# A change to a kernel

A Trainium2 kernel in raw Bass. Each change is traced through the code before it is run; then its result is given, and at the end why.

## The inputs

From the reference program:

~~~python
kernel_name = 'mk_conv_attn_hybrid_d4_conv_nchw128_r4_ca248a'
~~~

The reference program's inputs, by name, type and shape:

~~~text
x: float32 [16, 32, 16, 16]
L0_conv_A: float32 [16, 16]
L0_conv_Bm: float32 [16, 64]
L0_conv_Cm: float32 [64, 16]
L0_conv_D: float32 [64]
L0_conv_W_in: float32 [64, 32]
L0_conv_b_in: float32 [64]
L0_conv_W_out: float32 [32, 64]
L0_conv_b_out: float32 [32]
L0_conv_gamma: float32 [32]
L0_conv_beta: float32 [32]
L1_conv_w1: float32 [16, 32]
L1_conv_b1: float32 [16]
L1_conv_a1: float32 []
L1_conv_w2: float32 [16, 32]
L1_conv_b2: float32 [16]
L1_conv_a2: float32 []
L1_conv_wa: float32 [32, 32]
L1_conv_ba: float32 [32]
L1_conv_aa: float32 []
L2_attn_wq: float32 [32, 32]
L2_attn_wk: float32 [32, 32]
L2_attn_wv: float32 [32, 32]
L2_attn_wo: float32 [32, 32]
L2_attn_lora_A_q: float32 [8, 32]
L2_attn_lora_B_q: float32 [32, 8]
L2_attn_lora_A_k: float32 [8, 32]
L2_attn_lora_B_k: float32 [32, 8]
L2_attn_lora_A_v: float32 [8, 32]
L2_attn_lora_B_v: float32 [32, 8]
L2_ffn_W: float32 [32, 32]
L2_ffn_V: float32 [32, 32]
L2_ffn_gamma: float32 [32]
L2_ffn_beta: float32 [32]
L3_attn_fwd_in_proj: float32 [32, 164]
L3_attn_fwd_conv_w: float32 [96, 4]
L3_attn_fwd_conv_b: float32 [96]
L3_attn_fwd_A_log: float32 [4]
L3_attn_fwd_dt_bias: float32 [4]
L3_attn_fwd_D: float32 [4]
L3_attn_fwd_norm_w: float32 [64]
L3_attn_fwd_out_proj: float32 [64, 32]
L3_attn_bwd_in_proj: float32 [32, 164]
L3_attn_bwd_conv_w: float32 [96, 4]
L3_attn_bwd_conv_b: float32 [96]
L3_attn_bwd_A_log: float32 [4]
L3_attn_bwd_dt_bias: float32 [4]
L3_attn_bwd_D: float32 [4]
L3_attn_bwd_norm_w: float32 [64]
L3_attn_bwd_out_proj: float32 [64, 32]
L3_ffn_ffn_w1: float32 [33, 19, 32, 128]
L3_ffn_ffn_b1: float32 [33, 19, 128]
L3_ffn_ffn_w2: float32 [33, 19, 128, 32]
L3_ffn_ffn_b2: float32 [33, 19, 32]
L3_ffn_wq: float32 [33, 19, 32, 32]
L3_ffn_wk: float32 [33, 19, 32, 32]
L3_ffn_wv: float32 [33, 19, 32, 32]
L3_ffn_wo: float32 [33, 19, 32, 32]
L3_ffn_attn_mask: bool [33, 19]
L3_ffn_ffn_mask: bool [33, 19]
~~~

## The kernel

This version passes the check below. Parts that the changes do not touch are left out, as marked.

~~~python
from contextlib import ExitStack
import numpy as np
import concourse.bass as bass
from concourse import mybir
ALU = mybir.AluOpType
ACT = mybir.ActivationFunctionType
F32 = mybir.dt.float32
BF16 = mybir.dt.bfloat16
U32 = mybir.dt.uint32
I32 = mybir.dt.int32
AX = mybir.AxisListType.X
P = 128
B, C, T = 16, 32, 256
G = P // C
J = B // G
N = J * T
HALF = N // 2
TT = T // P
HEADS = 4
HD = C // HEADS
E2 = 2 * C
NS = 16
PH = E2 // HEADS
K = 4
UNROLL = 16
NB, NOPS, HID = 33, 19, 128
EPS = 1e-5
MASKED = -1e30
WEIGHTS = [
    ("ident", P), ("avg_c", P), ("block", P), ("eps", 1), ("zero", 1), ("one", 1),
# ... lines 31 to 45 left out
COL = {}
NW = 0
# ... lines 48 to 50 left out
CONSTS = [("identb", P), ("zeros", P), ("mask_above", P), ("mask_below", P), ("zeros2", P),
          ("sel_rows", 2 * G * P), ("sel_cols", 2 * G * HEADS)]
CCOL = {}
NC = 0
# ... lines 55 to 57 left out
def hybrid_block(nc, x, weights, consts, w1, b1, w2, b2, wq, wk, wv, wo, attn_mask, ffn_mask, out, upto=99, dump=None):
    with ExitStack() as ctx:
        def sb(name, shape, dt=F32):
            return ctx.enter_context(nc.sbuf_tensor(name, shape, dt))
        class Signals(dict):
            def __missing__(self, what):
                self[what] = ctx.enter_context(nc.semaphore("s_" + what.replace(" ", "_")))
                return self[what]
        s = Signals()
        class Chain:
            def __init__(self, eng, sem):
                self.eng, self.sem, self.n = eng, sem, 0
            def __call__(self, ins):
                self.n += 1
                ins.then_inc(self.sem, 1)
                self.eng.wait_ge(self.sem, self.n)
        ps = ctx.enter_context(nc.psum_tensor("ps", [P, 8, HALF], F32))
        wsb = sb("wsb", [P, NW])
        csb = sb("csb", [P, NC], BF16)
        def W(name, rows=P):
            at, w = COL[name]
            return wsb[0:rows, at:at + w]
        def CB(name, rows=P):
            at, w = CCOL[name]
            return csb[0:rows, at:at + w]
        def CB_pair(first, second):
            assert CCOL[first][0] + CCOL[first][1] == CCOL[second][0]
            return csb[:, CCOL[first][0]:CCOL[second][0] + CCOL[second][1]]
        def banks(a, b):
            return ps[:, a:b, :].rearrange("p a b -> p (a b)")
        X = sb("X", [P, N])
        xc = sb("xc", [P, N])
        sq = sb("sq", [P, N])
        xn = sb("xn", [P, N])
# ... lines 92 to 102 left out
        prob = sb("prob", [P, 2, 3 * HALF])
        oat = sb("oat", [P, N])
        lora = sb("lora", [P, 3, P])
        den = sb("den", [P, N])
# ... lines 107 to 109 left out
            def __init__(self):
                self.at = 0
            def __call__(self, *dims):
                n = int(np.prod(dims))
                v = arena[:, self.at:self.at + n]
                self.at += n
                assert self.at <= 29696
                names = " ".join("abcd"[:len(dims)])
                if len(dims) == 1:
                    return v
                return v.rearrange(f"p ({names}) -> p {names}", **dict(zip("abcd", dims)))
        at = Arena()
# ... lines 122 to 126 left out
        at = Arena()
# ... lines 128 to 135 left out
        nm = sb("nm", [P, 2, P], BF16)
        fst = sb("fst", [P, 8])
        at = Arena()
# ... lines 139 to 161 left out
        def halves(t):
            return [t[:, h * HALF:(h + 1) * HALF] for h in range(2)]
        def norm_tensor(pe, n):
            for h in range(2):
                pe.wait_ge(s["X ready"], n + 1)
                nc.tensor.matmul(ps[:, h, :], W("avg_c"), halves(X)[h], start=True, stop=True).then_inc(s["mean"], 1)
            for h in range(2):
                pe.wait_ge(s["squares"], 2 * n + h + 1)
                nc.tensor.matmul(ps[:, 2 + h, :], W("avg_c"), halves(sq)[h], start=True, stop=True).then_inc(s["variance"], 1)
        def norm_vector(dve, n):
            for h in range(2):
                dve.wait_ge(s["mean"], 2 * n + h + 1)
                nc.vector.tensor_tensor(halves(xc)[h], halves(X)[h], ps[:, h, :], ALU.subtract).then_inc(s["centred"], 1)
            for h in range(2):
                dve.wait_ge(s["sigma"], 2 * n + h + 1)
                nc.vector.reciprocal(halves(sq)[h], halves(sq)[h]).then_inc(s["1/sigma"], 1)
            for h in range(2):
                dve.wait_ge(s["1/sigma"], 2 * n + h + 1)
                nc.vector.tensor_tensor(halves(xn)[h], halves(xc)[h], halves(sq)[h], ALU.mult).then_inc(s["normalised"], 1)
        def norm_scalar(act, n):
            for h in range(2):
                act.wait_ge(s["centred"], 2 * n + h + 1)
                nc.scalar.activation(halves(sq)[h], halves(xc)[h], ACT.Square).then_inc(s["squares"], 1)
            for h in range(2):
                act.wait_ge(s["variance"], 2 * n + h + 1)
                nc.scalar.activation(halves(sq)[h], ps[:, 2 + h, :], ACT.Sqrt, bias=W("eps")).then_inc(s["sigma"], 1)
        def recur_tensor(pe, n, wt, states):
            for tc in range(TT):
                with pe.Fori(0, P // UNROLL) as turn:
                    t0 = turn * UNROLL
                    for k in range(UNROLL):
                        pe.wait_ge(s["state"], t0 + (n * T + tc * P + k + 1))
                        nc.tensor.matmul(ps[:, tc, :].rearrange("p (j t) -> p j t", j=J)[:, :, bass.ds(t0 + k, 1)],
                                         wt, states[:, :, bass.ds(t0 + (tc * P + k), 1)],
                                         start=False, stop=True, skip_group_check=True).then_inc(s["pre-state"], 1)
        def recur_scalar(act, n, func, states):
            for tc in range(TT):
                with act.Fori(0, P // UNROLL) as turn:
                    t0 = turn * UNROLL
                    for k in range(UNROLL):
                        act.wait_ge(s["pre-state"], t0 + (n * T + tc * P + k + 1))
                        nc.scalar.activation(states[:, :, bass.ds(t0 + (tc * P + k + 1), 1)],
                                             ps[:, tc, :].rearrange("p (j t) -> p j t", j=J)[:, :, bass.ds(t0 + k, 1)],
                                             func).then_inc(s["state"], 1)
        def dve_y(dve, d, quarter):
            dve.wait_ge(s["M products"], 3 * B * d + 12 * (quarter + 1))
            if quarter == 0 and d == 1:
                dve.wait_ge(s["M rows turned"], 1)
            src = ps[:, 6 + quarter % 2, :].rearrange("p (g a e) -> p a g e", g=G, a=TT)
            nc.vector.tensor_copy(yt[:, quarter * TT:(quarter + 1) * TT, :, :], src).then_inc(s["M y"], 1)
        at = Arena()
        w1z = at(G, HID)
        wbd = at(4, P)
# ... lines 215 to 223 left out
        op_at = sb("op_at", [1, 8], U32)
        masks = sb("masks", [1, 2, NB * NOPS], I32)
        either = at(NB * NOPS)[0:1].bitcast(I32)
        rnm = sb("rnm", [J * TT * G, 2, P], BF16)
        def routed(name, eng, attention, feed_forward, picked):
            count = [eng.alloc_register(f"n_{what}") for what in ("pick", "attention", "ffn")]
            for r in count:
                eng.reg_mov(r, 0)
            op, any_, use_a, use_f = (eng.alloc_register(r) for r in ("op", "any_mask", "attention_mask", "ffn_mask"))
            eng.wait_ge(s["op picked"], 1)
            eng.reg_load(op, op_at[0:1, 0:1])
            with eng.Fori(0, NB) as block_i:
                at_op = nc.s_assert_within(block_i * NOPS + eng.snap(op), 0, NB * NOPS - 1)
                eng.reg_load(any_, either[0:1, bass.ds(at_op, 1)])
                with eng.If_ne(any_, 0):
                    eng.reg_load(use_a, masks[0:1, 0, bass.ds(at_op, 1)])
                    eng.reg_load(use_f, masks[0:1, 1, bass.ds(at_op, 1)])
                    o = nc.s_assert_within(eng.snap(op), 0, NOPS - 1)
                    with eng.If_ne(use_a, 0):
                        attention(block_i, o, eng.snap(count[1]))
                        eng.reg_add(count[1], count[1], 1)
                    eng.reg_add(count[0], count[0], 1)
                    with eng.If_ne(use_f, 0):
                        feed_forward(block_i, o, eng.snap(count[2]))
                        eng.reg_add(count[2], count[2], 1)
                    picked(eng.snap(count[0]))
                    eng.wait_ge(s["op picked"], eng.snap(count[0]) + 1)
                    eng.sem_inc(s[name + " saw the pick"], 1)
                    eng.reg_load(op, op_at[0:1, 0:1])
        M_BLOCKS = (((0, 0), (0, 1), (1, 1)), ((0, 0), (1, 0), (1, 1)))
        block = ctx.enter_context(nc.Block())
        @block.sync
        def _(sp):
            sp.dma_start(Xj, xr).then_inc(s["x loaded"], 16)
            sp.dma_start(wsb[:], weights).then_inc(s["weights loaded"], 16)
            sp.dma_start(csb[:], consts).then_inc(s["consts loaded"], 16)
            if upto >= 4:
                sp.wait_ge(s["M weights"], 1)
                sp.wait_ge(s["normalised"], 8)
                for i in range(K):
                    for g in range(G):
                        sp.dma_start(xs[C * i:C * i + C, :, g, K - 1 - i:K - 1 - i + T],
                                     xn[C * g:C * g + C, :].rearrange("p (j t) -> p j t", j=J)).then_inc(s["M stack"], 16)
            if upto < 99:
                sp.wait_ge(s["stage done"], 1)
                if dump == "X":
                    sp.dma_start(out.rearrange("(j g) c h w -> (g c) j (h w)", g=G), Xj).then_inc(s["stored"], 16)
                sp.wait_ge(s["stored"], 16)
                return
            sp.dma_start(masks[:, 0, :], attn_mask.rearrange("(a n) o -> a (n o)", a=1)).then_inc(s["masks loaded"], 16)
            sp.dma_start(masks[:, 1, :], ffn_mask.rearrange("(a n) o -> a (n o)", a=1)).then_inc(s["masks loaded"], 16)
            sp.wait_ge(s["R cleared"], 1)
            def attention(i, op, n):
                for m, w in enumerate((wq, wk, wv, wo)):
                    for g in range(G):
                        sp.dma_start(wbd[C * g:C * g + C, m, C * g:C * g + C],
                                     w[bass.ds(i, 1), bass.ds(op, 1), :, :].rearrange("a b c d -> (a b c) d"))\
                            .then_inc(s["R attention weights"], 16)
            def feed_forward(i, op, n):
                at = (bass.ds(i, 1), bass.ds(op, 1))
                for g in range(G):
                    sp.dma_start(w1z[C * g:C * g + C, g, :], w1[at[0], at[1], :, :].rearrange("a b c d -> (a b c) d"))\
                        .then_inc(s["R ffn weights"], 16)
                sp.dma_start(b1s, b1[at[0], at[1], :].rearrange("a b (c d) -> (a b c) d", d=1)).then_inc(s["R ffn weights"], 16)
                sp.dma_start(w2s, w2[at[0], at[1], :, :].rearrange("a b c d -> (a b c) d")).then_inc(s["R ffn weights"], 16)
                sp.dma_start(b2s, b2[at[0], at[1], :].rearrange("a b (c d) -> (a b) c d", d=1).to_broadcast([G, C, 1]))\
                    .then_inc(s["R ffn weights"], 16)
            routed("sync", sp, attention, feed_forward, lambda n: None)
            sp.wait_ge(s["X ready"], 6)
            sp.dma_start(out.rearrange("(j g) c h w -> (g c) j (h w)", g=G), Xj).then_inc(s["stored"], 16)
            sp.wait_ge(s["stored"], 16)
        @block.tensor
        def _(pe):
# ... lines 297 to 467 left out
                nc.tensor.matmul(ps[:, tc, :], W("ident"), xnj[:, :, tc * P:(tc + 1) * P], start=True, stop=True)
# ... lines 469 to 512 left out
                def scores(b):
                    j, g = b // G, b % G
                    for n, (st_, tt_) in enumerate(blocks):
                        mm = nc.tensor.matmul(ps[:, 4 + b % 2, n * P:(n + 1) * P], bz[:, g, j, st_ * P:(st_ + 1) * P],
                                              cpj[:, j, tt_ * P:(tt_ + 1) * P], start=(n == 0), stop=(n == 2))
                    mm.then_inc(s["M CB"], 1)
# ... lines 519 to 574 left out
            def attention(i, op, n):
                pe.wait_ge(s["R attention weights"], n * 256 + 256)
                for m in range(3):
                    for h in range(2):
                        mm = nc.tensor.matmul(ps[:, 2 * m + h, :], wbd[:, m, :], halves(xn)[h], start=True, stop=True)
                    mm.then_inc(s["R proj"], 1)
                pe.wait_ge(s["R copied"], n * 3 + 3)
                for jt in range(J * TT):
                    mm = nc.tensor.matmul(ps[:, 6 + jt // 4, (jt % 4) * P:(jt % 4 + 1) * P], oat[:, jt * P:(jt + 1) * P],
                                          W("ident"), is_transpose=True, start=True, stop=True)
                mm.then_inc(s["R values turned"], 1)
                pe.wait_ge(s["R keys"], n + 1)
                q = rq[:, 0, :].rearrange("p (j t) -> p j t", j=J)
                for b in range(B):
                    j, g = b // G, b % G
                    if b >= 4:
                        pe.wait_ge(s["R max"], n * B + (b - 3))
                    for qt in range(TT):
                        mm = nc.tensor.matmul(ps[:, b % 4, qt * T:(qt + 1) * T], q[:, j, qt * P:(qt + 1) * P], rkz[:, g, j, :],
                                              start=True, stop=True)
                    mm.then_inc(s["R scores"], 1)
                pe.wait_ge(s["R max"], n * B + B)
                nc.tensor.matmul(ps[0:J * TT * G, 4, 0:P], rmb, W("neg_ident"), start=True, stop=True).then_inc(s["R max rows"], 1)
                pe.wait_ge(s["R max parts"], n * 2 + 2)
                pe.wait_ge(s["R values by token"], n + 1)
                rows = J * TT * G
                for b in range(B + 1):
                    if b < B:
                        j, g = b // G, b % G
                        if b >= 4:
                            pe.wait_ge(s["R exp"], n * B + (b - 3))
                        for kt in range(TT):
                            nc.tensor.matmul(ps[:, b % 4, kt * T:(kt + 1) * T], rkz[:, g, j, kt * P:(kt + 1) * P], q[:, j, :],
                                             start=(kt == 0), stop=False)
                            for qt in range(TT):
                                row = (j * TT + qt) * G + g
                                for part in range(2):
                                    c0 = kt * T + qt * P
                                    mm = nc.tensor.matmul(ps[:, b % 4, c0:c0 + P],
                                                          CB("identb", rows)[:, row:row + 1].to_broadcast([rows, P]),
                                                          rnm[:, part, :], start=False, stop=(kt == 1 and qt == 1 and part == 1))
                        mm.then_inc(s["R scores T"], 1)
                    if b >= 1:
                        j, g = (b - 1) // G, (b - 1) % G
                        pe.wait_ge(s["R exp"], n * B + b)
                        for kt in range(TT):
                            pk = prob[:, (b - 1) % 2, kt * T:(kt + 1) * T]
                            cols = slice((j % 2) * T, (j % 2 + 1) * T)
                            nc.tensor.matmul(ps[C * g:C * g + C, 4 + j // 2, cols], vt[:, j * TT + kt, C * g:C * g + C], pk,
                                             start=(kt == 0), stop=(kt == TT - 1))
                            mm = nc.tensor.matmul(ps[C * g:C * g + C, 6 + j // 2, cols], W("ones32"), pk,
                                                  start=(kt == 0), stop=(kt == TT - 1))
                        mm.then_inc(s["R pv"], 1)
                pe.wait_ge(s["R attended"], n + 1)
                for h in range(2):
                    mm = nc.tensor.matmul(ps[:, h, :], wbd[:, 3, :], halves(oat)[h], start=True, stop=True)
                mm.then_inc(s["R attention out"], 1)
                pe.wait_ge(s["R attention written"], n + 1)
            def feed_forward(i, op, n):
                pe.wait_ge(s["R ffn weights"], n * 112 + 112)
                for k in range(2 * G + 1):
                    if k < 2 * G:
                        if k >= 4:
                            done = s["R relu scalar"] if k % 2 == 0 else s["R relu vector"]
                            pe.wait_ge(done, n * 4 + (k - 4) // 2 + 1)
                        nc.tensor.matmul(ps[:, k % 4, :], w1z[:, k % G, :], halves(xn)[k // G], start=True, stop=True)\
                            .then_inc(s["R hidden"], 1)
                    if k >= 1:
                        m = k - 1
                        pe.wait_ge(s["R relu scalar"] if m % 2 == 0 else s["R relu vector"], n * 4 + m // 2 + 1)
                        g = m % G
                        nc.tensor.matmul(ps[C * g:C * g + C, 4 + m // G, :], w2s, hidden[:, m, :], start=True, stop=True)\
                            .then_inc(s["R ffn out"], 1)
            routed("tensor", pe, attention, feed_forward, lambda n: None)
        @block.scalar
        def _(act):
# ... lines 651 to 734 left out
            def attention(i, op, n):
                for m, dst in enumerate((rq[:, 0, :], rq[:, 1, :], oat[:])):
                    act.wait_ge(s["R proj"], n * 3 + (m + 1))
                    nc.scalar.activation(dst, banks(2 * m, 2 * m + 2), ACT.Copy).then_inc(s["R copied"], 1)
                act.wait_ge(s["R values turned"], n + 1)
                nc.scalar.activation(vt[:].rearrange("p a b -> p (a b)"), banks(6, 8), ACT.Copy).then_inc(s["R values by token"], 1)
                for b in range(B):
                    act.wait_ge(s["R scores T"], n * B + (b + 1))
                    if b >= 2:
                        act.wait_ge(s["R pv"], n * B + (b - 1))
                    nc.scalar.activation(prob[:, b % 2, 0:HALF], ps[:, b % 4, :], ACT.Exp, scale=C ** -0.5).then_inc(s["R exp"], 1)
            def feed_forward(i, op, n):
                act.wait_ge(s["R ffn weights"], n * 112 + 112)
                for k in range(0, 2 * G, 2):
                    act.wait_ge(s["R hidden"], n * 8 + (k + 1))
                    nc.scalar.activation(hidden[:, k, :], ps[:, k % 4, :], ACT.Relu, bias=b1s).then_inc(s["R relu scalar"], 1)
            routed("scalar", act, attention, feed_forward, lambda n: None)
        @block.vector
        def _(dve):
# ... lines 754 to 762 left out
            nc.vector.tensor_tensor(g1[:], W("block"), ps[:, 4, P:2 * P], ALU.mult).then_inc(s["L0 z bias"], 1)
            dve.wait_ge(s["L0 folds"], 2)
            nc.vector.scalar_tensor_tensor(g2[:], ps[:, 4, 2 * P:3 * P], W("L0_gamma"), W("block"), ALU.mult, ALU.mult)
            nc.vector.tensor_copy(u_brow[:], ps[0:1, 5, P:2 * P])
            nc.vector.tensor_tensor(o_b[:], W("L0_b_out"), ps[:, 5, 1:2], ALU.add).then_inc(s["L0 weights"], 1)
            dve.wait_ge(s["lora products"], 1)
            nc.vector.tensor_copy(lora[:].rearrange("p a b -> p (a b)"), ps[:, 6, 0:3 * P])
            norm_vector(dve, 0)
            nc.vector.tensor_copy(mv[:, 0, :], X[:, 0:2]).then_inc(s["start state"], 1)
            for h in range(2):
                dve.wait_ge(s["L0 out"], h + 1)
# ... lines 774 to 796 left out
            for b in range(B):
                j, g = b // G, b % G
                dve.wait_ge(s["L1 scores"], b + 1)
                nc.vector.reduce_max(mbx[:, j, :, C * g + NS], ps[:, b % 4, :].rearrange("p (q k) -> p q k", q=TT), AX)\
                    .then_inc(s["L1 max"], 1)
            dve.wait_ge(s["L1 max rows"], 1)
            nc.vector.tensor_tensor(e1m[:], pm[:, 0, :], ps[:, 4:6, :].rearrange("p a b -> p (a b)"), ALU.add)\
                .then_inc(s["L1 queries"], 1)
            dve.wait_ge(s["L1 pv"], B)
            link(nc.vector.reciprocal(den[:], ps[:, 6:8, :].rearrange("p a b -> p (a b)")))
            link(nc.vector.tensor_tensor(oat[:], den[:], ps[:, 4:6, :].rearrange("p a b -> p (a b)"), ALU.mult))
            nc.vector.tensor_tensor(X[:], X[:], oat[:], ALU.add).then_inc(s["X ready"], 1)
            if upto == 1:
                dve.wait_ge(s["X ready"], 2)
                nc.vector.memset(bn6[:, 0, 0:1], 0.0).then_inc(s["stage done"], 1)
                return
# ... lines 813 to 843 left out
            for b in range(B):
# ... lines 845 to 849 left out
                nc.vector.reduce_max(mbv[:, j, 1, g, :], banks(k0 + 1, k0 + 3).rearrange("p (h k) -> p h k", h=HEADS), AX)\
                    .then_inc(s["L2 max"], 1)
            dve.wait_ge(s["L2 max rows"], 1)
            nc.vector.tensor_copy(nm[:, 0, :], ps[:, 6, 0:P]).then_inc(s["L2 max parts"], 1)
            dve.wait_ge(s["L2 max parts"], 1)
            nc.vector.tensor_tensor(nm[:, 1, :], ps[:, 6, 0:P], nm[:, 0, :], ALU.subtract).then_inc(s["L2 max parts"], 1)
            dve.wait_ge(s["L2 pv"], B)
            link(nc.vector.reciprocal(den[:], banks(6, 8)))
            nc.vector.tensor_tensor(oat[:], den[:], banks(4, 6), ALU.mult).then_inc(s["L2 attended"], 1)
            for h in range(2):
                dve.wait_ge(s["L2 out"], h + 1)
                ins = nc.vector.tensor_tensor(halves(X)[h], halves(X)[h], ps[:, h, :], ALU.add)
            ins.then_inc(s["X ready"], 1)
            if upto == 2:
                dve.wait_ge(s["X ready"], 3)
                nc.vector.memset(bn6[:, 0, 0:1], 0.0).then_inc(s["stage done"], 1)
                return
# ... lines 867 to 942 left out
                    ins = nc.vector.tensor_scalar(bz[:, g, :, :].rearrange("p j t -> p (j t)"), bp, W("group_mask")[:, g:g + 1],
                                                  None, ALU.mult)
# ... lines 945 to 971 left out
            if upto == 4:
                dve.wait_ge(s["X ready"], 5)
                nc.vector.memset(bn6[:, 0, 0:1], 0.0).then_inc(s["stage done"], 1)
                return
            norm_vector(dve, 4)
            dve.wait_ge(s["masks loaded"], 32)
            nc.vector.memset(w1z, 0.0)
            nc.vector.memset(wbd, 0.0).then_inc(s["R cleared"], 1)
            link(nc.vector.tensor_tensor(either, masks[:, 0, :], masks[:, 1, :], ALU.max))
            dve.wait_ge(s["normalised"], 10)
            picks = s["first of tokens"]
            def pick(n):
                nc.vector.transpose(h0[:], xn[0:C, 0:C]).then_inc(picks, 1)
                dve.wait_ge(picks, n * 3 + 1)
                dve.sem_inc(s["vector pick step"], 1)
                nc.vector.max(best[:], h0[0:1, 0:NOPS]).then_inc(picks, 1)
                dve.wait_ge(picks, n * 3 + 2)
                dve.sem_inc(s["vector pick step"], 1)
                nc.vector.max_index(op_at[:], best[:], h0[0:1, 0:NOPS]).then_inc(picks, 1)
                dve.wait_ge(picks, n * 3 + 3)
                nc.vector.memset(h0[0:1, 0:1], 0.0).then_inc(s["op picked"], 1)
            def attention(i, op, n):
                dve.wait_ge(s["R copied"], n * 3 + 2)
                for g in range(G):
                    ins = nc.vector.tensor_scalar(rkz[:, g, :, :].rearrange("p j t -> p (j t)"), rq[:, 1, :],
                                                  W("group_mask")[:, g:g + 1], None, ALU.mult)
                ins.then_inc(s["R keys"], 1)
                for b in range(B):
                    j, g = b // G, b % G
                    dve.wait_ge(s["R scores"], n * B + (b + 1))
                    nc.vector.reduce_max(rmb.rearrange("p (j q g) -> p j q g", j=J, q=TT)[:, j, :, g],
                                         ps[:, b % 4, :].rearrange("p (q k) -> p q k", q=TT), AX).then_inc(s["R max"], 1)
                dve.wait_ge(s["R max rows"], n + 1)
                rows = J * TT * G
                nc.vector.tensor_copy(rnm[:, 0, :], ps[0:rows, 4, 0:P]).then_inc(s["R max parts"], 1)
                dve.wait_ge(s["R max parts"], n * 2 + 1)
                nc.vector.tensor_tensor(rnm[:, 1, :], ps[0:rows, 4, 0:P], rnm[:, 0, :], ALU.subtract).then_inc(s["R max parts"], 1)
                dve.wait_ge(s["R pv"], n * B + B)
                nc.vector.reciprocal(den[:], banks(6, 8)).then_inc(s["R reciprocal"], 1)
                dve.wait_ge(s["R reciprocal"], n + 1)
                nc.vector.tensor_tensor(oat[:], den[:], banks(4, 6), ALU.mult).then_inc(s["R attended"], 1)
                dve.wait_ge(s["R attention out"], n + 1)
                nc.vector.tensor_copy(xn[:], banks(0, 2)).then_inc(s["R attention written"], 1)
                dve.wait_ge(s["R attention written"], n + 1)
            def feed_forward(i, op, n):
                dve.wait_ge(s["R ffn weights"], n * 112 + 112)
                for k in range(1, 2 * G, 2):
                    dve.wait_ge(s["R hidden"], n * 8 + (k + 1))
                    nc.vector.tensor_scalar(hidden[:, k, :], ps[:, k % 4, :], b1s, 0.0, ALU.add, ALU.max)\
                        .then_inc(s["R relu vector"], 1)
                for h in range(2):
                    dve.wait_ge(s["R ffn out"], n * 8 + 4 * (h + 1))
                    ins = nc.vector.tensor_scalar(halves(xn)[h], ps[:, 4 + h, :], b2s, None, ALU.add)
                ins.then_inc(s["R ffn written"], 1)
                dve.wait_ge(s["R ffn written"], n + 1)
# ... lines 1027 to 1029 left out
def _grouped(w):
    out = np.zeros((P, P), np.float32)
    for g in range(G):
        out[C * g:C * g + w.shape[0], C * g:C * g + w.shape[1]] = w
    return out
def _slots(v):
    out = np.zeros(v.shape[:-1] + (G, C), np.float32)
    out[..., :, :v.shape[-1]] = v[..., None, :]
    return out.reshape(v.shape[:-1] + (P,))
def _pack(a):
    w = np.zeros((P, NW), np.float32)
    def put(name, v):
        at, width = COL[name]
        v = np.asarray(v, np.float32)
        if v.ndim == 1:
            v = v[:, None]
        assert v.shape[1] == width, (name, v.shape)
        w[:v.shape[0], at:at + width] = v
    eye = np.eye(P, dtype=np.float32)
# ... lines 1049 to 1052 left out
    put("avg_g", np.tile(np.eye(C), (G, G)) / G)
# ... lines 1054 to 1059 left out
    put("head_ones", np.tile(np.repeat(np.eye(HEADS), HD, axis=1).reshape(1, -1), (P, 1)))
    put("L0_W_in", np.tile(a["L0_conv_W_in"], (1, G)))
# ... lines 1062 to 1064 left out
    put("L0_W_outT", np.tile(a["L0_conv_W_out"].T, (1, G)))
# ... lines 1066 to 1069 left out
    put("L0_gamma", np.tile(a["L0_conv_gamma"], G))
    put("L0_b_out", np.tile(a["L0_conv_b_out"], G))
# ... lines 1072 to 1080 left out
    for n in "qkv":
        put(f"L2_A_{n}", np.tile(a["L2_attn_lora_A_" + n], (1, G)))
        put(f"L2_B_{n}T", np.tile(a["L2_attn_lora_B_" + n].T, (1, G)))
    freq = (1.0 / np.float32(10000.0) ** (np.arange(0, HD, 2, dtype=np.float32) / HD)).astype(np.float32)
    angle = np.arange(T, dtype=np.float32)[:, None] * freq[None, :]
    put("cos", np.tile(np.repeat(np.cos(angle), 2, axis=1).T, (P // HD, 1)))
    put("sin", np.tile(np.repeat(np.sin(angle), 2, axis=1).T, (P // HD, 1)))
    put("F_WT", _grouped(a["L2_ffn_W"].T))
    put("F_VT", _grouped(a["L2_ffn_V"].T))
    put("F_gamma", np.tile(a["L2_ffn_gamma"], G))
    put("F_beta", np.tile(a["L2_ffn_beta"], G))
    dtw, dtb, alog = np.zeros((P, 2, G, HEADS), np.float32), np.zeros((2, G, HEADS), np.float32), np.zeros((2, G, HEADS), np.float32)
    for d, name in enumerate(("fwd", "bwd")):
        m = {k: a[f"L3_attn_{name}_{k}"] for k in ("in_proj", "conv_w", "conv_b", "A_log", "dt_bias", "D", "norm_w", "out_proj")}
        taps = m["conv_w"].T if d == 0 else m["conv_w"].T[::-1]
        put(name + "_proj", np.tile(m["in_proj"][:, E2:2 * E2 + 2 * NS], (K, 1)))
# ... lines 1097 to 1100 left out
        put(name + "_bx", np.tile(m["conv_b"][None, :E2], (P, 1)))
        put(name + "_bB", _slots(m["conv_b"][E2:E2 + NS]))
        put(name + "_bC", _slots(m["conv_b"][E2 + NS:]))
        put(name + "_D", np.tile(np.repeat(m["D"], PH)[None], (P, 1)))
        put(name + "_norm", np.tile(m["norm_w"], 2))
# ... lines 1106 to 1114 left out
    put("row_head", np.tile(np.eye(HEADS), (P // HEADS, 1)))
    return w
def _pack_consts(dtype):
    c = np.zeros((P, NC), np.float32)
    def put(name, v):
        at, width = CCOL[name]
        c[:v.shape[0], at:at + width] = v
# ... lines 1122 to 1125 left out
    rows = np.zeros((2, G, HEADS, 2, G, P), np.float32)
    cols = np.zeros((2 * G * HEADS, 2 * G * HEADS), np.float32)
# ... lines 1128 to 1131 left out
    put("sel_rows", np.tile(rows.reshape(32, -1), (3, 1)))
    put("sel_cols", np.tile(cols, (3, 1)))
    return c.astype(dtype)
def _words(mask):
    padded = np.zeros(mask.shape + (4,), np.uint8)
    padded[..., 0] = mask.view(np.uint8)
    return padded.view(np.int32)[..., 0]
def kernel(**inputs):
# ... lines 1140 to 1152 left out
    args = {k: nc.dram_tensor(k, v.shape, mybir.dt.from_np(v.dtype), kind="ExternalInput").ap() for k, v in arrays.items()}
    args["out"] = nc.dram_tensor("out", (B, C, 16, 16), F32, kind="ExternalOutput").ap()
# ... lines 1155 to 1157 left out
~~~

## The check

Each version is built for the chip and then run in the instruction-level simulator with its race detector on. The run must end, and the outputs must be finite and agree with the reference within bounds. A version can fail by a data race, a semaphore race, a deadlock, NaN or inf, wrong values, a read of memory that it has not written, or a refusal by the build. The simulator fills memory that was never written with NaN and refuses most reads of bytes that still belong to an earlier tile.

## Change 1, to the kernel above

~~~diff
--- before.py
+++ after.py
@@ -22,12 +22,13 @@
 NS = 16
 PH = E2 // HEADS
 K = 4
-UNROLL = 16
 NB, NOPS, HID = 33, 19, 128
+STEPS = 6
+assert STEPS * STEPS >= NB
 EPS = 1e-5
 MASKED = -1e30
 WEIGHTS = [
-    ("ident", P), ("avg_c", P), ("block", P), ("eps", 1), ("zero", 1), ("one", 1),
+    ("ident", P), ("avg_c", P), ("avg_by_group", G), ("block", P), ("eps", 1), ("one", 1),
     ("L0_W_in", P), ("L0_BmT", P), ("L0_AT", P), ("L0_Cm", P), ("L0_W_outT", P),
     ("L0_D", 1), ("L0_b_in", 1), ("L0_W_inT", E2), ("L0_beta", 1), ("L0_gamma", 1), ("L0_b_out", 1),
     ("ones_row", HALF),
@@ -88,6 +89,7 @@
         X = sb("X", [P, N])
         xc = sb("xc", [P, N])
         sq = sb("sq", [P, N])
+        sigma = sb("sigma", [P, J * TT * G])
         xn = sb("xn", [P, N])
         u_w = sb("u_w", [P, P])
         g1 = sb("g1", [P, P])
@@ -167,42 +169,49 @@
                 nc.tensor.matmul(ps[:, h, :], W("avg_c"), halves(X)[h], start=True, stop=True).then_inc(s["mean"], 1)
             for h in range(2):
                 pe.wait_ge(s["squares"], 2 * n + h + 1)
-                nc.tensor.matmul(ps[:, 2 + h, :], W("avg_c"), halves(sq)[h], start=True, stop=True).then_inc(s["variance"], 1)
+                for jt in range(h * 4, h * 4 + 4):
+                    mm = nc.tensor.matmul(ps[:, h, jt * G:(jt + 1) * G], sq[:, jt * P:(jt + 1) * P], W("avg_by_group"),
+                                          start=True, stop=True)
+                mm.then_inc(s["variance"], 1)
+            for h in range(2):
+                pe.wait_ge(s["1/sigma"], 2 * n + h + 1)
+                for jt in range(h * 4, h * 4 + 4):
+                    mm = nc.tensor.matmul(ps[:, 2 + h, (jt % 4) * P:(jt % 4 + 1) * P],
+                                          sq[:, jt * P:(jt + 1) * P], W("ident"),
+                                          start=True, stop=True)
+                mm.then_inc(s["1/sigma rows"], 1)
         def norm_vector(dve, n):
             for h in range(2):
                 dve.wait_ge(s["mean"], 2 * n + h + 1)
                 nc.vector.tensor_tensor(halves(xc)[h], halves(X)[h], ps[:, h, :], ALU.subtract).then_inc(s["centred"], 1)
             for h in range(2):
                 dve.wait_ge(s["sigma"], 2 * n + h + 1)
-                nc.vector.reciprocal(halves(sq)[h], halves(sq)[h]).then_inc(s["1/sigma"], 1)
-            for h in range(2):
-                dve.wait_ge(s["1/sigma"], 2 * n + h + 1)
-                nc.vector.tensor_tensor(halves(xn)[h], halves(xc)[h], halves(sq)[h], ALU.mult).then_inc(s["normalised"], 1)
+                cols = sigma[:, h * 4 * G:(h + 1) * 4 * G]
+                nc.vector.reciprocal(cols, cols).then_inc(s["1/sigma by token"], 1)
+                dve.wait_ge(s["1/sigma by token"], 2 * n + h + 1)
+                nc.vector.tensor_copy(halves(sq)[h].rearrange("p (a c) -> p a c", c=C),
+                                      cols.unsqueeze(2).to_broadcast([P, 4 * G, C])).then_inc(s["1/sigma"], 1)
+            for h in range(2):
+                dve.wait_ge(s["1/sigma rows"], 2 * n + h + 1)
+                nc.vector.tensor_tensor(halves(xn)[h], halves(xc)[h], ps[:, 2 + h, :], ALU.mult).then_inc(s["normalised"], 1)
         def norm_scalar(act, n):
             for h in range(2):
                 act.wait_ge(s["centred"], 2 * n + h + 1)
                 nc.scalar.activation(halves(sq)[h], halves(xc)[h], ACT.Square).then_inc(s["squares"], 1)
             for h in range(2):
                 act.wait_ge(s["variance"], 2 * n + h + 1)
-                nc.scalar.activation(halves(sq)[h], ps[:, 2 + h, :], ACT.Sqrt, bias=W("eps")).then_inc(s["sigma"], 1)
+                cols = slice(h * 4 * G, (h + 1) * 4 * G)
+                nc.scalar.activation(sigma[:, cols], ps[:, h, cols], ACT.Sqrt, bias=W("eps")).then_inc(s["sigma"], 1)
         def recur_tensor(pe, n, wt, states):
-            for tc in range(TT):
-                with pe.Fori(0, P // UNROLL) as turn:
-                    t0 = turn * UNROLL
-                    for k in range(UNROLL):
-                        pe.wait_ge(s["state"], t0 + (n * T + tc * P + k + 1))
-                        nc.tensor.matmul(ps[:, tc, :].rearrange("p (j t) -> p j t", j=J)[:, :, bass.ds(t0 + k, 1)],
-                                         wt, states[:, :, bass.ds(t0 + (tc * P + k), 1)],
-                                         start=False, stop=True, skip_group_check=True).then_inc(s["pre-state"], 1)
+            for t in range(T):
+                pe.wait_ge(s["state"], n * T + t + 1)
+                nc.tensor.matmul(ps[:, t // P, :].rearrange("p (j t) -> p j t", j=J)[:, :, t % P], wt, states[:, :, t],
+                                 start=False, stop=True, skip_group_check=True).then_inc(s["pre-state"], 1)
         def recur_scalar(act, n, func, states):
-            for tc in range(TT):
-                with act.Fori(0, P // UNROLL) as turn:
-                    t0 = turn * UNROLL
-                    for k in range(UNROLL):
-                        act.wait_ge(s["pre-state"], t0 + (n * T + tc * P + k + 1))
-                        nc.scalar.activation(states[:, :, bass.ds(t0 + (tc * P + k + 1), 1)],
-                                             ps[:, tc, :].rearrange("p (j t) -> p j t", j=J)[:, :, bass.ds(t0 + k, 1)],
-                                             func).then_inc(s["state"], 1)
+            for t in range(T):
+                act.wait_ge(s["pre-state"], n * T + t + 1)
+                nc.scalar.activation(states[:, :, t + 1], ps[:, t // P, :].rearrange("p (j t) -> p j t", j=J)[:, :, t % P],
+                                     func).then_inc(s["state"], 1)
         def dve_y(dve, d, quarter):
             dve.wait_ge(s["M products"], 3 * B * d + 12 * (quarter + 1))
             if quarter == 0 and d == 1:
@@ -211,6 +220,8 @@
             nc.vector.tensor_copy(yt[:, quarter * TT:(quarter + 1) * TT, :, :], src).then_inc(s["M y"], 1)
         at = Arena()
         w1z = at(G, HID)
+        w1s = at(HID)
+        w4 = at(4, C)
         wbd = at(4, P)
         hidden = at(2 * G, HALF)
         rq = at(2, N)
@@ -223,33 +234,40 @@
         best = sb("best", [1, 8])
         op_at = sb("op_at", [1, 8], U32)
         masks = sb("masks", [1, 2, NB * NOPS], I32)
-        either = at(NB * NOPS)[0:1].bitcast(I32)
-        rnm = sb("rnm", [J * TT * G, 2, P], BF16)
+        flags = prob[0:1].rearrange("p a b -> p (a b)")[:, 0:(NB + 1) * NOPS].rearrange("p (n o) -> p n o", n=NB + 1)
+        skipped = sb("skipped", [1, NOPS])
+        acting = sb("acting", [1, (NB + 1) * NOPS], I32)
+        rnm = nm[0:J * TT * G]
         def routed(name, eng, attention, feed_forward, picked):
             count = [eng.alloc_register(f"n_{what}") for what in ("pick", "attention", "ffn")]
             for r in count:
                 eng.reg_mov(r, 0)
-            op, any_, use_a, use_f = (eng.alloc_register(r) for r in ("op", "any_mask", "attention_mask", "ffn_mask"))
+            op, at, use_a, use_f = (eng.alloc_register(r) for r in ("op", "block", "attention_mask", "ffn_mask"))
             eng.wait_ge(s["op picked"], 1)
             eng.reg_load(op, op_at[0:1, 0:1])
-            with eng.Fori(0, NB) as block_i:
-                at_op = nc.s_assert_within(block_i * NOPS + eng.snap(op), 0, NB * NOPS - 1)
-                eng.reg_load(any_, either[0:1, bass.ds(at_op, 1)])
-                with eng.If_ne(any_, 0):
-                    eng.reg_load(use_a, masks[0:1, 0, bass.ds(at_op, 1)])
-                    eng.reg_load(use_f, masks[0:1, 1, bass.ds(at_op, 1)])
-                    o = nc.s_assert_within(eng.snap(op), 0, NOPS - 1)
-                    with eng.If_ne(use_a, 0):
-                        attention(block_i, o, eng.snap(count[1]))
-                        eng.reg_add(count[1], count[1], 1)
-                    eng.reg_add(count[0], count[0], 1)
-                    with eng.If_ne(use_f, 0):
-                        feed_forward(block_i, o, eng.snap(count[2]))
-                        eng.reg_add(count[2], count[2], 1)
-                    picked(eng.snap(count[0]))
-                    eng.wait_ge(s["op picked"], eng.snap(count[0]) + 1)
-                    eng.sem_inc(s[name + " saw the pick"], 1)
-                    eng.reg_load(op, op_at[0:1, 0:1])
+            eng.reg_load(at, acting[0:1, bass.ds(nc.s_assert_within(eng.snap(op), 0, NOPS - 1), 1)])
+            with eng.Fori(0, STEPS):
+                with eng.If_lt(at, NB):
+                    with eng.Fori(0, STEPS):
+                        with eng.If_lt(at, NB):
+                            i = nc.s_assert_within(eng.snap(at), 0, NB - 1)
+                            o = nc.s_assert_within(eng.snap(op), 0, NOPS - 1)
+                            at_op = nc.s_assert_within(i * NOPS + o, 0, NB * NOPS - 1)
+                            eng.reg_load(use_a, masks[0:1, 0, bass.ds(at_op, 1)])
+                            eng.reg_load(use_f, masks[0:1, 1, bass.ds(at_op, 1)])
+                            with eng.If_ne(use_a, 0):
+                                attention(i, o, eng.snap(count[1]))
+                                eng.reg_add(count[1], count[1], 1)
+                            eng.reg_add(count[0], count[0], 1)
+                            with eng.If_ne(use_f, 0):
+                                feed_forward(i, o, eng.snap(count[2]))
+                                eng.reg_add(count[2], count[2], 1)
+                            picked(eng.snap(count[0]))
+                            eng.wait_ge(s["op picked"], eng.snap(count[0]) + 1)
+                            eng.sem_inc(s[name + " saw the pick"], 1)
+                            eng.reg_load(op, op_at[0:1, 0:1])
+                            after = nc.s_assert_within(eng.snap(at) * NOPS + NOPS + eng.snap(op), 0, (NB + 1) * NOPS - 1)
+                            eng.reg_load(at, acting[0:1, bass.ds(after, 1)])
         M_BLOCKS = (((0, 0), (0, 1), (1, 1)), ((0, 0), (1, 0), (1, 1)))
         block = ctx.enter_context(nc.Block())
         @block.sync
@@ -257,6 +275,8 @@
             sp.dma_start(Xj, xr).then_inc(s["x loaded"], 16)
             sp.dma_start(wsb[:], weights).then_inc(s["weights loaded"], 16)
             sp.dma_start(csb[:], consts).then_inc(s["consts loaded"], 16)
+            sp.dma_start(masks[:, 0, :], attn_mask.rearrange("(a n) o -> a (n o)", a=1)).then_inc(s["masks loaded"], 16)
+            sp.dma_start(masks[:, 1, :], ffn_mask.rearrange("(a n) o -> a (n o)", a=1)).then_inc(s["masks loaded"], 16)
             if upto >= 4:
                 sp.wait_ge(s["M weights"], 1)
                 sp.wait_ge(s["normalised"], 8)
@@ -270,20 +290,15 @@
                     sp.dma_start(out.rearrange("(j g) c h w -> (g c) j (h w)", g=G), Xj).then_inc(s["stored"], 16)
                 sp.wait_ge(s["stored"], 16)
                 return
-            sp.dma_start(masks[:, 0, :], attn_mask.rearrange("(a n) o -> a (n o)", a=1)).then_inc(s["masks loaded"], 16)
-            sp.dma_start(masks[:, 1, :], ffn_mask.rearrange("(a n) o -> a (n o)", a=1)).then_inc(s["masks loaded"], 16)
-            sp.wait_ge(s["R cleared"], 1)
+            sp.wait_ge(s["normalised"], 10)
             def attention(i, op, n):
                 for m, w in enumerate((wq, wk, wv, wo)):
-                    for g in range(G):
-                        sp.dma_start(wbd[C * g:C * g + C, m, C * g:C * g + C],
-                                     w[bass.ds(i, 1), bass.ds(op, 1), :, :].rearrange("a b c d -> (a b c) d"))\
-                            .then_inc(s["R attention weights"], 16)
+                    sp.dma_start(w4[:, m, :], w[bass.ds(i, 1), bass.ds(op, 1), :, :].rearrange("a b c d -> (a b) c d")
+                                 .to_broadcast([G, C, C])).then_inc(s["R attention weights"], 16)
             def feed_forward(i, op, n):
                 at = (bass.ds(i, 1), bass.ds(op, 1))
-                for g in range(G):
-                    sp.dma_start(w1z[C * g:C * g + C, g, :], w1[at[0], at[1], :, :].rearrange("a b c d -> (a b c) d"))\
-                        .then_inc(s["R ffn weights"], 16)
+                sp.dma_start(w1s, w1[at[0], at[1], :, :].rearrange("a b c d -> (a b) c d").to_broadcast([G, C, HID]))\
+                    .then_inc(s["R ffn weights"], 16)
                 sp.dma_start(b1s, b1[at[0], at[1], :].rearrange("a b (c d) -> (a b c) d", d=1)).then_inc(s["R ffn weights"], 16)
                 sp.dma_start(w2s, w2[at[0], at[1], :, :].rearrange("a b c d -> (a b c) d")).then_inc(s["R ffn weights"], 16)
                 sp.dma_start(b2s, b2[at[0], at[1], :].rearrange("a b (c d) -> (a b) c d", d=1).to_broadcast([G, C, 1]))\
@@ -573,7 +588,7 @@
                 return
             norm_tensor(pe, 4)
             def attention(i, op, n):
-                pe.wait_ge(s["R attention weights"], n * 256 + 256)
+                pe.wait_ge(s["R attention weights spread"], n + 1)
                 for m in range(3):
                     for h in range(2):
                         mm = nc.tensor.matmul(ps[:, 2 * m + h, :], wbd[:, m, :], halves(xn)[h], start=True, stop=True)
@@ -631,12 +646,14 @@
                 mm.then_inc(s["R attention out"], 1)
                 pe.wait_ge(s["R attention written"], n + 1)
             def feed_forward(i, op, n):
-                pe.wait_ge(s["R ffn weights"], n * 112 + 112)
+                pe.wait_ge(s["R ffn weights"], n * 64 + 64)
                 for k in range(2 * G + 1):
                     if k < 2 * G:
                         if k >= 4:
                             done = s["R relu scalar"] if k % 2 == 0 else s["R relu vector"]
                             pe.wait_ge(done, n * 4 + (k - 4) // 2 + 1)
+                        if k < G:
+                            pe.wait_ge(s["R first weights spread"], n * G + (k + 1))
                         nc.tensor.matmul(ps[:, k % 4, :], w1z[:, k % G, :], halves(xn)[k // G], start=True, stop=True)\
                             .then_inc(s["R hidden"], 1)
                     if k >= 1:
@@ -744,7 +761,8 @@
                         act.wait_ge(s["R pv"], n * B + (b - 1))
                     nc.scalar.activation(prob[:, b % 2, 0:HALF], ps[:, b % 4, :], ACT.Exp, scale=C ** -0.5).then_inc(s["R exp"], 1)
             def feed_forward(i, op, n):
-                act.wait_ge(s["R ffn weights"], n * 112 + 112)
+                act.preload_act_table(ACT.Relu)
+                act.wait_ge(s["R ffn weights"], n * 64 + 64)
                 for k in range(0, 2 * G, 2):
                     act.wait_ge(s["R hidden"], n * 8 + (k + 1))
                     nc.scalar.activation(hidden[:, k, :], ps[:, k % 4, :], ACT.Relu, bias=b1s).then_inc(s["R relu scalar"], 1)
@@ -769,6 +787,15 @@
             nc.vector.tensor_copy(lora[:].rearrange("p a b -> p (a b)"), ps[:, 6, 0:3 * P])
             norm_vector(dve, 0)
             nc.vector.tensor_copy(mv[:, 0, :], X[:, 0:2]).then_inc(s["start state"], 1)
+            dve.wait_ge(s["masks loaded"], 32)
+            either = flags.rearrange("p n o -> p (n o)")[:, 0:NB * NOPS]
+            link(nc.vector.tensor_tensor(acting[:, 0:NB * NOPS], masks[:, 0, :], masks[:, 1, :], ALU.max))
+            link(nc.vector.tensor_copy(either, acting[:, 0:NB * NOPS]))
+            link(nc.vector.memset(flags[:, NB, :], float(NB)))
+            for i in reversed(range(NB)):
+                link(nc.vector.scalar_tensor_tensor(skipped[:], flags[:, i + 1, :], -float(i), flags[:, i, :], ALU.add, ALU.mult))
+                link(nc.vector.tensor_tensor(flags[:, i, :], flags[:, i + 1, :], skipped[:], ALU.subtract))
+            link(nc.vector.tensor_copy(acting[:], flags.rearrange("p n o -> p (n o)")))
             for h in range(2):
                 dve.wait_ge(s["L0 out"], h + 1)
                 link(nc.vector.scalar_tensor_tensor(halves(X)[h], ps[:, 2 + h, :], o_b[:], halves(X)[h], ALU.add, ALU.add))
@@ -802,10 +829,13 @@
             dve.wait_ge(s["L1 max rows"], 1)
             nc.vector.tensor_tensor(e1m[:], pm[:, 0, :], ps[:, 4:6, :].rearrange("p a b -> p (a b)"), ALU.add)\
                 .then_inc(s["L1 queries"], 1)
-            dve.wait_ge(s["L1 pv"], B)
-            link(nc.vector.reciprocal(den[:], ps[:, 6:8, :].rearrange("p a b -> p (a b)")))
-            link(nc.vector.tensor_tensor(oat[:], den[:], ps[:, 4:6, :].rearrange("p a b -> p (a b)"), ALU.mult))
-            nc.vector.tensor_tensor(X[:], X[:], oat[:], ALU.add).then_inc(s["X ready"], 1)
+            for h in range(2):
+                dve.wait_ge(s["L1 pv"], B // 2 * (h + 1))
+                cols = slice(h * HALF, (h + 1) * HALF)
+                link(nc.vector.reciprocal(den[:, cols], banks(6, 8)[:, cols]))
+                link(nc.vector.tensor_tensor(oat[:, cols], den[:, cols], banks(4, 6)[:, cols], ALU.mult))
+                ins = nc.vector.tensor_tensor(X[:, cols], X[:, cols], oat[:, cols], ALU.add)
+            ins.then_inc(s["X ready"], 1)
             if upto == 1:
                 dve.wait_ge(s["X ready"], 2)
                 nc.vector.memset(bn6[:, 0, 0:1], 0.0).then_inc(s["stage done"], 1)
@@ -853,9 +883,12 @@
             nc.vector.tensor_copy(nm[:, 0, :], ps[:, 6, 0:P]).then_inc(s["L2 max parts"], 1)
             dve.wait_ge(s["L2 max parts"], 1)
             nc.vector.tensor_tensor(nm[:, 1, :], ps[:, 6, 0:P], nm[:, 0, :], ALU.subtract).then_inc(s["L2 max parts"], 1)
-            dve.wait_ge(s["L2 pv"], B)
-            link(nc.vector.reciprocal(den[:], banks(6, 8)))
-            nc.vector.tensor_tensor(oat[:], den[:], banks(4, 6), ALU.mult).then_inc(s["L2 attended"], 1)
+            for h in range(2):
+                dve.wait_ge(s["L2 pv"], B // 2 * (h + 1))
+                cols = slice(h * HALF, (h + 1) * HALF)
+                link(nc.vector.reciprocal(den[:, cols], banks(6, 8)[:, cols]))
+                ins = nc.vector.tensor_tensor(oat[:, cols], den[:, cols], banks(4, 6)[:, cols], ALU.mult)
+            ins.then_inc(s["L2 attended"], 1)
             for h in range(2):
                 dve.wait_ge(s["L2 out"], h + 1)
                 ins = nc.vector.tensor_tensor(halves(X)[h], halves(X)[h], ps[:, h, :], ALU.add)
@@ -974,10 +1007,6 @@
                 nc.vector.memset(bn6[:, 0, 0:1], 0.0).then_inc(s["stage done"], 1)
                 return
             norm_vector(dve, 4)
-            dve.wait_ge(s["masks loaded"], 32)
-            nc.vector.memset(w1z, 0.0)
-            nc.vector.memset(wbd, 0.0).then_inc(s["R cleared"], 1)
-            link(nc.vector.tensor_tensor(either, masks[:, 0, :], masks[:, 1, :], ALU.max))
             dve.wait_ge(s["normalised"], 10)
             picks = s["first of tokens"]
             def pick(n):
@@ -991,6 +1020,12 @@
                 dve.wait_ge(picks, n * 3 + 3)
                 nc.vector.memset(h0[0:1, 0:1], 0.0).then_inc(s["op picked"], 1)
             def attention(i, op, n):
+                dve.wait_ge(s["R attention weights"], n * 64 + 64)
+                for m in range(4):
+                    ins = nc.vector.tensor_tensor(wbd[:, m, :].rearrange("p (g c) -> p g c", g=G),
+                                                  w4[:, m, :].unsqueeze(1).to_broadcast([P, G, C]),
+                                                  W("block").rearrange("p (g c) -> p g c", g=G), ALU.mult)
+                ins.then_inc(s["R attention weights spread"], 1)
                 dve.wait_ge(s["R copied"], n * 3 + 2)
                 for g in range(G):
                     ins = nc.vector.tensor_scalar(rkz[:, g, :, :].rearrange("p j t -> p (j t)"), rq[:, 1, :],
@@ -1006,15 +1041,21 @@
                 nc.vector.tensor_copy(rnm[:, 0, :], ps[0:rows, 4, 0:P]).then_inc(s["R max parts"], 1)
                 dve.wait_ge(s["R max parts"], n * 2 + 1)
                 nc.vector.tensor_tensor(rnm[:, 1, :], ps[0:rows, 4, 0:P], rnm[:, 0, :], ALU.subtract).then_inc(s["R max parts"], 1)
-                dve.wait_ge(s["R pv"], n * B + B)
-                nc.vector.reciprocal(den[:], banks(6, 8)).then_inc(s["R reciprocal"], 1)
-                dve.wait_ge(s["R reciprocal"], n + 1)
-                nc.vector.tensor_tensor(oat[:], den[:], banks(4, 6), ALU.mult).then_inc(s["R attended"], 1)
+                for h in range(2):
+                    dve.wait_ge(s["R pv"], n * B + B // 2 * (h + 1))
+                    cols = slice(h * HALF, (h + 1) * HALF)
+                    nc.vector.reciprocal(den[:, cols], banks(6, 8)[:, cols]).then_inc(s["R reciprocal"], 1)
+                    dve.wait_ge(s["R reciprocal"], n * 2 + (h + 1))
+                    ins = nc.vector.tensor_tensor(oat[:, cols], den[:, cols], banks(4, 6)[:, cols], ALU.mult)
+                ins.then_inc(s["R attended"], 1)
                 dve.wait_ge(s["R attention out"], n + 1)
                 nc.vector.tensor_copy(xn[:], banks(0, 2)).then_inc(s["R attention written"], 1)
                 dve.wait_ge(s["R attention written"], n + 1)
             def feed_forward(i, op, n):
-                dve.wait_ge(s["R ffn weights"], n * 112 + 112)
+                dve.wait_ge(s["R ffn weights"], n * 64 + 64)
+                for g in range(G):
+                    nc.vector.tensor_scalar(w1z[:, g, :], w1s, W("group_mask")[:, g:g + 1], None, ALU.mult)\
+                        .then_inc(s["R first weights spread"], 1)
                 for k in range(1, 2 * G, 2):
                     dve.wait_ge(s["R hidden"], n * 8 + (k + 1))
                     nc.vector.tensor_scalar(hidden[:, k, :], ps[:, k % 4, :], b1s, 0.0, ALU.add, ALU.max)\
@@ -1050,6 +1091,7 @@
     put("neg_ident", -eye)
     put("block", _grouped(np.ones((C, C))))
     put("avg_c", _grouped(np.full((C, C), 1.0 / C)))
+    put("avg_by_group", np.repeat(np.eye(G), C, axis=0) / C)
     put("avg_g", np.tile(np.eye(C), (G, G)) / G)
     put("eps", np.full(P, EPS))
     put("one", np.ones(P))
~~~

### Trace

1. The hunks, in order.
- Constants: `UNROLL` out, `STEPS = 6` in; weight `zero` out, `avg_by_group` [128,4] in.
- New SBUF tensor `sigma` [128,32] fp32.
- Norm: variance per token into banks 0/1, `sigma`, broadcast into `sq`, turned into banks 2/3; new semaphores "1/sigma by token", "1/sigma rows".
- Recurrence: `Fori` replaced by a Python loop over T.
- Arena gains `w1s`, `w4`, loses `either`; `flags` aliases `prob`; new `skipped`, `acting`; `rnm` aliases `nm`.
- `routed`: a 6×6 loop jumping through `acting`.
- Sync: mask loads moved up; "R cleared" replaced by "normalised" 10; broadcast loads into `w4`, `w1s`.
- Tensor, scalar: new counts, "spread" waits, `preload_act_table`.
- Vector: builds `acting`; L1, L2, R epilogues split in halves; memsets removed; spreads `wbd`, `w1z`.
- `_pack`: `avg_by_group`.

2. Sizes: G=4, J=4, N=1024, HALF=512, TT=2. Variance: `lhsT = sq[:, jt*128:(jt+1)*128]`, rhs [128,4], output [token, g]. h=0 writes bank 0 columns 0..15; h=1, jt=4..7, bank 1 columns 16..31. `norm_scalar` reads `ps[:, h, cols]` with cols 0:16, 16:32. They match. Each matmul is `start=True, stop=True` on its own columns; the Trainium skill, "PSUM — Partial Sum Buffer", states that a first matmul clears bits, not data, so the neighbours' results stay.

3. Does the variance overwrite the mean in bank h while vector reads it? The tensor wait is "squares" ≥ 2n+h+1, which follows "centred" ≥ 2n+h+1, raised by the subtract that reads bank h. Ordered. Scalar reads bank 0 after "variance" 2n+1 while tensor writes bank 1: different banks. The next call's mean waits "X ready", which follows "normalised", hence "sigma".

4. `sq` reuse. Vector's copy into `halves(sq)[h]` follows "sigma" ← "variance" h, carried by the last of four matmuls reading that half; matmuls complete in program order (the Trainium skill, "TensorE: Matmul & The Clock Gate"). The copy waits "1/sigma by token" for the reciprocal. Layout: a = jt_local·4+g, so `sq[token, jt*128 + g*32 + c]` = 1/σ. A matmul with `ident` gives out[(g c), token] in bank 2+h, columns (jt%4)·128. This matches `halves(xc)[h]`. The multiply waits "1/sigma rows" and has one PSUM input. Every semaphore rises by 2 per call.

5. Waits lost after the norm. Tensor formerly left `norm_tensor` early; it now leaves after "1/sigma" 2n+2, and vector reads banks 2/3 until "normalised". Question: can a later matmul write bank 2 or 3 before that? In R attention, projections wait "R attention weights spread", and vector spreads after `dve.wait_ge(s["normalised"], 10)`; the feed-forward waits "R first weights spread" likewise. For n=0..3 the following tensor lines are left out. Question on banks 0/1: unchanged readers end earlier than before.

6. Recurrence. Old indices t0+k plus tc·128 equal t; waits n·256+t+1 are the same: t=0 waits 1, t=128 moves to bank 1 column 0, t=255 waits 256 and writes `states[..., 256]`. `start=False` relies on bits: the printed line 468 writes the whole bank with `start=True` first; the first recurrence's seed is left out. If the seed matmul covers the bank, the variance's cleared bits do not matter.

7. `acting`. flags[33]=33; step i: skipped=(f[i+1]−i)·m, f[i]=f[i+1]−skipped. m=1 gives i, m=0 gives f[i+1]. i=32, m=1: skipped 1, f=32. This needs m∈{0,1}; `_words` places one mask byte in each int32. 646 floats fit `prob` (3072). All on partition 0, each linked. `flags[:, i, :]` is read and written in separate instructions, except none in place. "masks loaded" 32 covers both DMAs. First writes to `prob` by scalar follow the L0 vector work, later in vector's order behind links. `acting` is fully written before any `reg_load`, which follows "op picked".

8. Routing. `after` = at·19+19+op = row at+1, new op; at=32 gives 627+op ≤ 645. 36 steps ≥ 33 blocks. The old loop tested block i against the current op, continuing from i+1 after a pick: same sequence. `after` snaps `at` and `op` after `reg_load(op)`; `snap` is taken anew. When at=33 the inner and outer bodies are skipped on every engine alike. `at` here is a local register and shadows the arena only inside `routed`.

9. Counts. Attention: four DMAs ×16 = 64, vector waits n·64+64. Feed-forward: w1s, b1s, w2s, b2s = 64 (old 7×16=112). Source `(a b) c d` is [1,32,32], broadcast [4,32,32] into [128,32]; row g·32+c holds w[c]. Times `block` yields the block-diagonal with zeros, so the memset is not needed. `w1z[:, g, :]` = `w1s` × group mask, zero elsewhere; all four g written before tensor's k=g wait n·4+k+1.

10. Reuse across blocks. Sync loads `w4`/`w1s` for the next block after "op picked" count+1, raised by vector after its pick. Vector's reads of `w4`, `w1s` complete before "spread" increments, which feed tensor, then "R attention written"/"R ffn written" that vector waits on. Only the last of four `wbd` writes increments; the printed `rkz` loop is the same form, and the vector queue is strict FIFO with one increment at the tail. Tensor's reads of `wbd` end at "R attention out", waited by vector; reads of `w1z` at "R hidden" 8, which vector waits for k=7.

11. First loads into the arena. Sync waited "R cleared", a vector memset after `norm_vector(dve, 4)`; it now waits "normalised" 10, raised at the same point, and also "op picked" 1. Earlier arena users of layer M precede "X ready" 5, which the norm waits for. Arena growth is 128+128−627 elements: it shrinks. SBUF: `sigma` 128 B, `skipped` 76 B, `acting` 2584 B, `rnm` −512 B, weights +12 B; the total cannot be formed.

12. Split epilogues. R: b=0..7 have j=0,1 and write banks 4 and 6; b=8..15 write 5 and 7. "R pv" 8 frees banks 4, 6 while tensor writes 5, 7. "R reciprocal" n·2+h+1 matches. Writing `oat` half 0 early: tensor's transposes of `oat` ended at "R values turned", upstream of pv. `rnm` in `nm` is written before it is read; L2's use is long over. For L1 and L2 the tensor loops are left out; whether b 0..7 fill only banks 4 and 6 there is not printed. The L2 max rows in bank 6 are read before pv.

13. Legality. Removal of `zero`: no printed use; users would sit in left-out lines, and the diff touches none. `preload_act_table` and `If_lt`: the Trainium skill does not say. fp32 `sq` as stationary operand goes through `matmul`, as `oat` does.

14. Weighing. No printed line leaves an access unordered or a count unmet. The riskiest new printed access is vector's read of banks 4 and 6 while tensor still writes; `dve.wait_ge(s["R pv"], n * B + B // 2 * (h + 1))` with `4 + j // 2` closes it. Residual risk: banks 2/3 after norms 0..3, the L1/L2 layouts, space and registers. The forecast is a pass.

Verdict before the run: it passes the check (chance of passing: 66 in 100).

### Result

The version passed the check.

## Why change 1 passed

A near version failed with a data race:

~~~text
PsumBankConflict: PSUM bank conflict (core 0): DVE READ(ps) and the earlier PE WRITE(ps) both use PSUM bank 6, partitions 0-31, and nothing orders them: the earlier instruction is PE instruction #377 and engine DVE is only synchronized with PE instructions through #371.
Prior Instruction I-911 :  PE Matmult out=[dt.float32@ps_set+3328:[[4096, 32], [1, 256]]] in=[dt.float32@prob_set+256:[[3072, 128], [1, 256]], dt.float32@wsb_set+2129:[[5427, 128], [1, 32]]] start_tensor_calc=False stop_tensor_calc=True tile_size=(128, 32) tile_position=(0, 0)  update:S[s_L1_pv]++1
[cut]
~~~

From that version to this one:

~~~diff
--- before.py
+++ after.py
@@ -830,7 +830,7 @@
             nc.vector.tensor_tensor(e1m[:], pm[:, 0, :], ps[:, 4:6, :].rearrange("p a b -> p (a b)"), ALU.add)\
                 .then_inc(s["L1 queries"], 1)
-            for j in range(J):
-                dve.wait_ge(s["L1 pv"], G * (j + 1))
-                cols = slice(j * T, (j + 1) * T)
+            for h in range(2):
+                dve.wait_ge(s["L1 pv"], B // 2 * (h + 1))
+                cols = slice(h * HALF, (h + 1) * HALF)
                 link(nc.vector.reciprocal(den[:, cols], banks(6, 8)[:, cols]))
                 link(nc.vector.tensor_tensor(oat[:, cols], den[:, cols], banks(4, 6)[:, cols], ALU.mult))
@@ -884,7 +884,7 @@
             dve.wait_ge(s["L2 max parts"], 1)
             nc.vector.tensor_tensor(nm[:, 1, :], ps[:, 6, 0:P], nm[:, 0, :], ALU.subtract).then_inc(s["L2 max parts"], 1)
-            for j in range(J):
-                dve.wait_ge(s["L2 pv"], G * (j + 1))
-                cols = slice(j * T, (j + 1) * T)
+            for h in range(2):
+                dve.wait_ge(s["L2 pv"], B // 2 * (h + 1))
+                cols = slice(h * HALF, (h + 1) * HALF)
                 link(nc.vector.reciprocal(den[:, cols], banks(6, 8)[:, cols]))
                 ins = nc.vector.tensor_tensor(oat[:, cols], den[:, cols], banks(4, 6)[:, cols], ALU.mult)
@@ -1042,9 +1042,9 @@
                 dve.wait_ge(s["R max parts"], n * 2 + 1)
                 nc.vector.tensor_tensor(rnm[:, 1, :], ps[0:rows, 4, 0:P], rnm[:, 0, :], ALU.subtract).then_inc(s["R max parts"], 1)
-                for j in range(J):
-                    dve.wait_ge(s["R pv"], n * B + G * (j + 1))
-                    cols = slice(j * T, (j + 1) * T)
+                for h in range(2):
+                    dve.wait_ge(s["R pv"], n * B + B // 2 * (h + 1))
+                    cols = slice(h * HALF, (h + 1) * HALF)
                     nc.vector.reciprocal(den[:, cols], banks(6, 8)[:, cols]).then_inc(s["R reciprocal"], 1)
-                    dve.wait_ge(s["R reciprocal"], n * J + (j + 1))
+                    dve.wait_ge(s["R reciprocal"], n * 2 + (h + 1))
                     ins = nc.vector.tensor_tensor(oat[:, cols], den[:, cols], banks(4, 6)[:, cols], ALU.mult)
                 ins.then_inc(s["R attended"], 1)
~~~

The riskiest place is the split epilogues: vector reads banks 4 and 6 while tensor still writes pv results. The rule comes from the Trainium skill, "PSUM — Partial Sum Buffer": two engines on one bank × quadrant collide even on disjoint columns. So here, where each piece spans all 128 partitions and later batches are still being written, a split on a bank boundary, with a wait for all batches of that bank, keeps the two apart. A bank holds 512 fp32, which is two values of j at T = 256.

In the printed R loop the outputs go to banks `4 + j // 2` and `6 + j // 2`. `dve.wait_ge(s["R pv"], n * B + B // 2 * (h + 1))` waits for 8 batches, all of j = 0 and 1. Later pv writes land in banks 5 and 7.

The near version waited `G * (j + 1)` = 4 on "L1 pv" and read columns 0..255 of bank 6. The message's matmul writes `ps_set+3328` = 6·512 + 256: bank 6, columns 256..511, partitions 0-31, raising "L1 pv". That is likely batch 4 (j = 1, g = 0), which a wait for 4 does not cover. The L1 tensor lines are left out. Message and skill page agree. The R split by j has the same overlap by the printed code, and L2 likely; neither was reached (not run). The base kernel was protected by waiting for all `B`.

On a chip. No chip run of this version is shown, and a pass in the simulator leaves that open.

The trace in hindsight. Steps 12 and 14 decided it: "R pv" 8 frees banks 4 and 6 while tensor writes 5 and 7. Step 9 is false as worded where it has all four g written before tensor's wait: n·4+k+1 covers only the slices up to k, which is enough because the matmul of that k reads slice k alone.

The pass settles, for the simulator only, banks 2/3 after norms 0..3 and the L1/L2 layouts; space, registers, `zero`, `If_lt` and `preload_act_table` passed the build.

Resting on left-out lines: step 5 (norms 0..3), step 6 (the seeds), step 7 (first `prob` writes), step 11 (layer M's arena users), step 12 (L1, L2), step 13 (`zero`). Step 5 omitted the new Sqrt read of banks 0/1, which tensor's "1/sigma" wait covers. Step 10 took vector's FIFO queue as completion order for the four `wbd` writes.

To carry over. When a PSUM epilogue is split to start while matmuls still run, check that each piece's wait covers every matmul write to the bank × quadrant it reads, not only to its own columns, unless the later writes themselves wait for that read.
